# A change to a kernel

A Trainium2 kernel in raw Bass. Each change is traced through the code before it is run; then its result is given, and at the end why.

## The inputs

From the reference program:

~~~python
kernel_name = 'mk_perceiver_d4_seqx_r4_54b6b7'
~~~

The reference program's inputs, by name, type and shape:

~~~text
x: float32 [1, 128, 256]
ctx_1024: float32 [1, 12544, 256]
_lenS2: int32 [1]
mask_1x1xSxS2_if1: int32 [1, 1, 128, 12544]
L0_xattn_Wq: float32 [256, 256]
L0_xattn_Wk: float32 [256, 256]
L0_xattn_Wv: float32 [256, 256]
L0_xattn_gru_wi: float32 [768, 256]
L0_xattn_gru_wh: float32 [768, 256]
L0_xattn_gru_bi: float32 [768]
L0_xattn_gru_bh: float32 [768]
L0_xattn_slot_norm_w: float32 [256]
L0_xattn_input_norm_w: float32 [256]
L0_attn_qK: float32 [256, 256]
L0_attn_qV: float32 [256, 256]
L0_attn_kK: float32 [256, 256]
L0_attn_kV: float32 [256, 256]
L0_attn_vK: float32 [256, 256]
L0_attn_vV: float32 [256, 256]
L0_attn_pK: float32 [256, 256]
L0_attn_pV: float32 [256, 256]
L0_attn_fK: float32 [1024, 256]
L0_attn_fV: float32 [1024, 256]
L0_ffn_w_gate: float32 [768, 256]
L0_ffn_w_up: float32 [768, 256]
L0_ffn_w_down: float32 [256, 768]
L1_xattn_W: float32 [256, 256]
L1_xattn_b: float32 [256]
L1_attn_Wqkv: float32 [768, 256]
L1_attn_bqkv: float32 [768]
L1_attn_Wo: float32 [256, 256]
L1_attn_bo: float32 [256]
L1_ffn_Wg: float32 [256, 16]
L1_ffn_w1: float32 [16, 256, 1024]
L1_ffn_w2: float32 [16, 1024, 256]
L2_xattn_w_q: float32 [256, 256]
L2_xattn_w_k: float32 [256, 256]
L2_xattn_w_v: float32 [256, 256]
L2_xattn_w_o: float32 [256, 256]
L2_attn_Wq: float32 [256, 256]
L2_attn_Wk: float32 [256, 256]
L2_attn_Wv: float32 [256, 256]
L2_attn_Wb: float32 [256, 4]
L2_attn_conv_w_q: float32 [256, 4]
L2_attn_conv_w_k: float32 [256, 4]
L2_attn_conv_w_v: float32 [256, 4]
L2_attn_fir_short_w: float32 [4, 64, 5]
L2_attn_fir_long_w: float32 [4, 64, 64]
L2_attn_mlp_w1: float32 [272, 256]
L2_attn_mlp_b1: float32 [256]
L2_attn_mlp_w2: float32 [256, 4]
L2_attn_mlp_b2: float32 [4]
L2_attn_logit_temp: float32 [1]
L2_attn_conv_res_logit: float32 [4]
L2_attn_rms_w: float32 [64]
L2_attn_Wo: float32 [256, 256]
L2_ffn_wqkv: float32 [2, 256, 1536]
L2_ffn_q_scale: float32 [2, 64]
L2_ffn_k_scale: float32 [2, 64]
L2_ffn_wo: float32 [2, 512, 256]
L2_ffn_ln_g: float32 [2, 256]
L2_ffn_ln_b: float32 [2, 256]
L2_ffn_w1: float32 [2, 256, 1364]
L2_ffn_b1: float32 [2, 1364]
L2_ffn_w2: float32 [2, 682, 256]
L2_ffn_b2: float32 [2, 256]
L3_attn_Wq: float32 [256, 1024]
L3_attn_bq: float32 [1024]
L3_attn_Wkv: float32 [256, 256]
L3_attn_bkv: float32 [256]
L3_attn_Wo: float32 [1024, 256]
L3_ffn_t_emb: float32 [4, 256]
L3_ffn_sw1: float32 [256, 512]
L3_ffn_sb1: float32 [512]
L3_ffn_sw3: float32 [256, 512]
L3_ffn_sb3: float32 [512]
L3_ffn_sw2: float32 [512, 256]
L3_ffn_sb2: float32 [256]
L3_ffn_w1: float32 [8, 256, 256]
L3_ffn_b1: float32 [8, 256]
L3_ffn_w2: float32 [8, 256, 256]
L3_ffn_b2: float32 [8, 256]
~~~

## The kernel

This version passes the check below. Parts that the changes do not touch are left out, as marked.

~~~python
from contextlib import ExitStack
import numpy as np
import concourse.bass as bass
from concourse import mybir
ALU = mybir.AluOpType
ACT = mybir.ActivationFunctionType
F32 = mybir.dt.float32
BF16 = mybir.dt.bfloat16
I32 = mybir.dt.int32
X_AXIS = mybir.AxisListType.X
PSUM_BANK = 512
P = 128
D = 256
DC = D // P
CTX = 12544
TILE = 7
GROUP = TILE * P
GROUPS = CTX // GROUP
# ... lines 19 to 24 left out
class Stage:
# ... lines 26 to 30 left out
    def sb(self, name, shape, dt=F32):
        return self.mem.enter_context(self.nc.sbuf_tensor(f"{self.name}_{name}", shape, dt))
    def psum(self, name, banks=1):
        return self.mem.enter_context(self.nc.psum_tensor(f"{self.name}_{name}", [P, banks * PSUM_BANK], F32))
    def pack(self, dram, spec):
        buf = self.sb("weights", [P, sum(n for _, n in spec)])
        at, parts = 0, {}
        for name, n in spec:
            parts[name] = buf[:, at:at + n]
            at += n
# ... lines 41 to 52 left out
    def link(ins):
        count[0] += 1
        ins.then_inc(sem, 1)
        eng.wait_ge(sem, count[0])
    return link
def await_count(eng, sem, count):
    if not (isinstance(count, int) and count <= 0):
# ... lines 60 to 62 left out
def spread(ap, n):
    return ap.unsqueeze(2).to_broadcast([ap.shape[0], ap.shape[1], n])
def repeat(ap, n):
    return ap.unsqueeze(1).to_broadcast([ap.shape[0], n, ap.shape[1]])
def product(pe, out, pairs):
    for i, (lhs, rhs) in enumerate(pairs):
        last = pe.matmul(out, lhs, rhs, start=i == 0, stop=i == len(pairs) - 1)
    return last
def transposes(pe, out, src, ident, n):
    for c in range(n):
        last = pe.transpose(out[:, c, :], src[:, c * P:(c + 1) * P], ident)
    return last
def norm_buffers(st, tag):
    return st.sb(f"{tag}_stats", [P, 6]), st.sb(f"{tag}_mv", [P, 4])
def norm_vector(dve, link, st, tag, x, out, bufs, eps=LN_EPS):
# ... lines 78 to 82 left out
    link(dve.reciprocal(mv[:, 2:3], mv[:, 3:4]))
# ... lines 84 to 88 left out
def softmax_vector(dve, link, st, tag, src, e, small, scale, mask=None):
    heads, n = e.shape[1], e.shape[2]
    if mask is not None:
        link(dve.scalar_tensor_tensor(out=e, in0=src, scalar=scale, in1=repeat(mask, heads),
                                      op0=ALU.mult, op1=ALU.add))
        src = e
    link(dve.tensor_reduce(small[:, 0, :], src, X_AXIS, ALU.max))
    dve.tensor_tensor(e, src, spread(small[:, 0, :], n), ALU.subtract).then_inc(st(f"{tag}_shifted"), 1)
    dve.wait_ge(st(f"{tag}_exp"), 1)
    link(dve.tensor_reduce(small[:, 1, :], e, X_AXIS, ALU.add))
    link(dve.reciprocal(small[:, 0, :], small[:, 1, :]))
    dve.tensor_tensor(e, e, spread(small[:, 0, :], n), ALU.mult).then_inc(st(f"{tag}_probs"), 1)
    dve.wait_ge(st(f"{tag}_probs"), 1)
def softmax_scalar(act, st, tag, e, scale):
    act.wait_ge(st(f"{tag}_shifted"), 1)
    act.activation(e, e, ACT.Exp, scale=scale).then_inc(st(f"{tag}_exp"), 1)
def residual_vector(dve, st, x, add, ready):
    dve.wait_ge(st(ready), 1)
    dve.tensor_tensor(x, x, add, ALU.add).then_inc(st("residual"), 1)
    dve.wait_ge(st("residual"), 1)
SLOT_SPEC = [("wq", DC * D), ("wk", DC * D), ("wv", DC * D), ("wi", DC * 3 * D), ("wh", DC * 3 * D),
# ... lines 110 to 115 stand in the diff
        square = st.sb("square", [P, 2 * HALF, D])
        square_d = st.sb("square_d", [P, TILE - TILE // 2, D])
        ms = st.sb("ms", [P, GROUPS * TILE])
        rows = T["ctx_rows"]
        with nc.Block() as block:
            @block.sync
            def _(sp):
                def load(i, b, first=False):
                    group, tile = (i * 2 + b, i * (2 * TILE) + b * TILE) if first else \
                        (sp.snap(i * 2 + b), sp.snap(i * (2 * TILE) + b * TILE))
                    if not first:
                        sp.wait_ge(st(f"rows_in{b}"), i * 16)
                    sp.dma_start(K.ctx[:, bass.ds(tile, TILE), 0:D],
                                 rows[bass.ds(group, 1)].rearrange("o p t d -> p (o t) d")
                                 ).then_inc(st(f"rows_in{b}"), 16)
                load(0, 0, first=True)
                load(0, 1, first=True)
                with sp.Fori(1, GROUPS // 2) as i:
                    load(i, 0)
                    load(i, 1)
            @block.scalar
            def _(act):
                def squares(i, b, first=False):
# ... lines 139 to 141 left out
                    for t in range(HALF):
                        tile = i * (2 * TILE) + b * TILE + t
                        act.activation(square[:, b * HALF + t:b * HALF + t + 1, :], K.ctx[:, bass.ds(tile, 1), 0:D], ACT.Square,
                                       accum_out=ms[:, bass.ds(tile, 1)]).then_inc(st("ms_s"), 1)
                squares(0, 0, first=True)
                squares(0, 1, first=True)
                with act.Fori(1, GROUPS // 2) as i:
# ... lines 149 to 151 left out
                act.activation(K.ctx[:, :, D], ms[:, :], ACT.Sqrt).then_inc(st("rms"), 1)
            @block.vector
            def _(dve):
                def squares(i, b, first=False):
                    dve.wait_ge(st(f"rows_in{b}"), i * 16 + 16)
                    some = bass.ds(i * (2 * TILE) + b * TILE + HALF, TILE - HALF)
                    if not first:
                        dve.wait_ge(st("ms_d"), i * 2 + b)
                    dve.tensor_tensor(square_d[:, :], K.ctx[:, some, 0:D], K.ctx[:, some, 0:D], ALU.mult).then_inc(st("squared"), 1)
                    dve.wait_ge(st("squared"), i * 2 + b + 1)
                    dve.tensor_reduce(ms[:, some], square_d[:, :], X_AXIS, ALU.add).then_inc(st("ms_d"), 1)
                squares(0, 0, first=True)
                squares(0, 1)
                with dve.Fori(1, GROUPS // 2) as i:
                    squares(i, 0)
                    squares(i, 1)
                dve.wait_ge(st("ms_s"), GROUPS * HALF)
                dve.wait_ge(st("ms_d"), GROUPS)
                link = linked(dve, st("ms_mean"))
                link(dve.tensor_scalar(ms[:, :], ms[:, :], 1.0 / D, SLOT_EPS, ALU.mult, ALU.add))
                dve.wait_ge(st("rms"), 1)
                dve.reciprocal(K.rinv[:, :], K.ctx[:, :, D]).then_inc(st("rinv"), 1)
                dve.wait_ge(st("rinv"), 1)
def stage_slots(nc, K, T):
    with Stage(nc, "slots") as st:
        wbuf, W = st.pack(nc, SLOT_SPEC)
# ... lines 178 to 184 stand in the diff
        normedT = st.sb("normedT", [P, DC, P])
        qT = st.sb("qT", [P, DC, P])
        qkT = st.sb("qkT", [P, DC, P])
        pooled = st.sb("pooled", [P, D + 1])
        pooledT = st.sb("pooledT", [P, DC, P])
        updT = st.sb("updT", [P, DC, P])
        gate = st.sb("gate", [P, 2 * D])
# ... lines 192 to 294 stand in the diff
                    act.activation(cand[:, :], cand[:, :], ACT.Tanh).then_inc(st("cand"), 1)
            @block.vector
            def _(dve):
# ... lines 298 to 303 stand in the diff
                    dve.tensor_scalar(small[:, 1:2], small[:, 0:1], 1.0 / D, SLOT_EPS, ALU.mult, ALU.add).then_inc(st("ms"), 1)
                    dve.wait_ge(st("rms"), it + 1)
# ... lines 306 to 367 stand in the diff
                    link(dve.tensor_tensor(hcand[:, :], hcand[:, :], gate[:, 0:D], ALU.mult))
                    dve.tensor_tensor(cand[:, :], cand[:, :], hcand[:, :], ALU.add).then_inc(st("cand_in"), 1)
                    dve.wait_ge(st("cand"), it + 1)
                    link(dve.tensor_tensor(hcand[:, :], slots[:, :], cand[:, :], ALU.subtract))
                    link(dve.tensor_tensor(hcand[:, :], hcand[:, :], gate[:, D:2 * D], ALU.mult))
                    link(dve.tensor_tensor(slots[:, :], hcand[:, :], cand[:, :], ALU.add))
                link(dve.tensor_tensor(K.x, K.x, slots[:, :], ALU.add))
def probs_transposed(pe, st, tag, out, e, ident):
    pe.wait_ge(st(f"{tag}_probs"), 1)
    for h in range(e.shape[1]):
        last = pe.transpose(out[:, h, :], e[:, h, :], ident)
    last.then_inc(st(f"{tag}_probsT_mm"), 1)
PATT = [("kk", DC * D), ("kv", DC * D), ("qk", DC * D), ("qv", DC * D), ("vk", DC * D), ("vv", DC * D),
        ("pk", DC * D), ("pv", DC * D), ("fk", DC * 4 * D), ("fv", 4 * DC * D), ("head_mask", 8)]
HEADS16 = 16
HEAD16 = D // HEADS16
def stage_pattention(nc, K, T):
    with Stage(nc, "patt") as st:
        wbuf, W0 = st.pack(nc, PATT)
        W = {n: chunks(ap, 4 * D if n == "fk" else D) for n, ap in W0.items() if n != "head_mask"}
# ... lines 388 to 394 left out
        qT = st.sb("qT", [P, DC, P])
# ... lines 396 to 404 left out
        sc = st.psum("scores", 4)
        mm = st.psum("mm", 4)
        heads = sc[:, :].rearrange("p (h k) -> p h k", k=P)
        headsT = mm[:, :].rearrange("p (h k) -> p h k", k=P)
        s_of = {"k": sc[:, 0:D], "q": sc[:, 512:512 + D], "v": sc[:, 1024:1024 + D], "p": sc[:, 1536:1536 + D]}
        t_of = {n: mm[:, 512 * i:512 * i + D].rearrange("p (c k) -> p c k", k=P) for i, n in enumerate("kqvp")}
        hT_mm = mm[:, 1536:1536 + D].rearrange("p (c k) -> p c k", k=P)
        kT_mm = sc[:, 0:D].rearrange("p (c k) -> p c k", k=P)
        qT_mm = sc[:, 512:512 + D].rearrange("p (c k) -> p c k", k=P)
        v_mm = sc[:, 1024:1024 + D]
        o_mm, oT_mm = sc[:, 0:D], sc[:, 512:512 + D].rearrange("p (c k) -> p c k", k=P)
        p_mm = mm[:, 0:D]
        h2T_mm = mm[:, 512:512 + D].rearrange("p (c k) -> p c k", k=P)
        f_sc = sc[:, 0:4 * D]
        fT_mm = mm[:, 0:4 * D].rearrange("p (c k) -> p c k", k=P)
        f_mm = sc[:, 1536:1536 + D]
        with nc.Block() as block:
# ... lines 422 to 435 left out
            def _(pe):
# ... lines 437 to 445 left out
                for n, out in (("k", kT_mm), ("q", qT_mm)):
# ... lines 447 to 452 left out
                pe.wait_ge(st("qT"), 1)
                pe.wait_ge(st("v"), 1)
                pe.wait_ge(st("kblk"), 1)
                for c in range(DC):
                    for j in range(2):
                        last = pe.matmul(heads[:, 8 * c + 4 * j:8 * c + 4 * j + 4, :], qT[:, c], kblk[:, c, 4 * j:4 * j + 4, :],
# ... lines 459 to 485 left out
            def _(dve):
# ... lines 487 to 491 left out
                for n in "kqv":
                    dve.wait_ge(st(f"{n}_scores"), 1)
                    softmax_vector(dve, link, st, n, s_of[n].unsqueeze(1), e[n][:, :], small[:, :, 0:1], 1.0)
# ... lines 495 to 502 left out
                dve.wait_ge(st("qT_mm"), 1)
                dve.tensor_copy(qT[:, :], qT_mm).then_inc(st("qT"), 1)
# ... lines 505 to 530 left out
QFFN = 768
# ... lines 532 to 536 left out
def stage_quantised(nc, K, T):
    with Stage(nc, "quant") as st:
        wbuf, W = st.pack(nc, QUANT_SPEC)
# ... lines 540 to 549 left out
        gate = st.sb("gate", [P, QFFN])
# ... lines 551 to 567 left out
        with nc.Block() as block:
# ... lines 569 to 572 left out
            def _(act):
                norm_scalar(act, st, "ln", lnb)
                act.wait_ge(st("gate_ready"), 1)
                act.activation(sig[:, :], gate[:, :], ACT.Sigmoid).then_inc(st("sigmoid"), 1)
            @block.gpsimd
            def _(pool):
                for i in range(5):
                    pool.wait_ge(st("row_max"), i + 1)
                    pool.partition_all_reduce(small[:, 1:2], small[:, 0:1], P,
                                              bass.bass_isa.ReduceOp.max).then_inc(st("all_max"), 1)
            @block.tensor
            def _(pe):
# ... lines 585 to 595 left out
                for mm, wT, done in ((mm_up, upT, "up_mm"), (mm_gate, gateT, "gate_mm")):
                    for a, b in ((0, 512), (512, QFFN)):
                        last = product(pe, mm[:, a:b], [(hT[:, c], wT[:, c, a:b]) for c in range(DC)])
                    last.then_inc(st(done), 1)
# ... lines 600 to 604 left out
            def _(dve):
                link = linked(dve, st("vector_step"))
                def quantise(n, x, src, signal):
                    dve.tensor_reduce(small[:, 0:1], src, X_AXIS, ALU.max, apply_absolute_value=True).then_inc(st("row_max"), 1)
# ... lines 609 to 623 left out
                dve.tensor_tensor(blocks, blocks, spread(bmax[:, :], QBLOCK), ALU.mult).then_inc(st("weights_q"), 1)
# ... lines 625 to 645 left out
class CtxAttention:
    def __init__(self, st, K, T, scale, qT, pad=None, load_rows=False):
        self.load_rows = load_rows
        self.st, self.K, self.T, self.scale, self.qT, self.pad = st, K, T, scale, qT, pad
        self.ctxT = st.sb("ctxT", [P, 2, DC, GROUP])
# ... lines 651 to 654 left out
        scores = st.psum("scores", 4)
        self.sc = [scores[:, b * 1024:b * 1024 + GROUP] for b in range(2)]
        self.turned = st.psum("turned", 2)
        self.eT_mm = self.turned[:, 0:GROUP].rearrange("p (t k) -> p t k", k=P)
        self.at = st.psum("attended", 1)[:, 0:D]
    def sync(self, sp):
        st = self.st
        def load(i, b, first=False):
            group = i * 2 + b
            if not first:
                group, done = sp.snap(i * 2 + b), sp.snap(i + 0)
                sp.wait_ge(st(f"scored{b}"), done)
            sp.dma_start(self.ctxT[:, b], self.T["ctxT"][bass.ds(group, 1)].rearrange("o p c m -> p (o c) m")
                         ).then_inc(st(f"ctxT_in{b}"), 16)
            if self.load_rows:
                tile = i * (2 * TILE) + b * TILE
                if not first:
                    tile, before = sp.snap(tile), sp.snap(i * 16)
                    sp.wait_ge(st(f"rows_in{b}"), before)
                sp.dma_start(self.K.ctx[:, bass.ds(tile, TILE), 0:D], self.T["ctx_rows"][bass.ds(group, 1)].rearrange("o p t d -> p (o t) d")
                             ).then_inc(st(f"rows_in{b}"), 16)
        load(0, 0, first=True)
        load(0, 1, first=True)
# ... lines 678 to 680 left out
    def tensor(self, pe):
        st, K = self.st, self.K
        ctxT, e, eT = self.ctxT, self.e, self.eT
        def score(i, b, first=False):
            pe.wait_ge(st(f"ctxT_in{b}"), i * 16 + 16)
            if not first:
                pe.wait_ge(st(f"exp{b}"), i)
            for lo, hi in ((0, KEYS_A), (KEYS_A, GROUP)):
                last = product(pe, self.sc[b][:, lo:hi], [(self.qT[:, c], ctxT[:, b, c, lo:hi]) for c in range(DC)])
            last.then_inc(st(f"scored{b}"), 1)
        def turn(i, b, first=False):
            pe.wait_ge(st(f"exp{b}"), i + 1)
# ... lines 693 to 697 left out
        def attend(i, b, first=False):
            if self.load_rows:
                pe.wait_ge(st(f"rows_in{b}"), i * 16 + 16)
            pe.wait_ge(st("turned"), i * 4 + 2 * b + 2)
            if not first:
                pe.wait_ge(st("added"), i * 2 + b)
            for t in range(TILE):
                last = pe.matmul(self.at.unsqueeze(1), eT[:, b, t], K.ctx[:, bass.ds(i * (2 * TILE) + b * TILE + t, 1), 0:D],
                                 start=t == 0, stop=t == TILE - 1)
            last.then_inc(st("attended"), 1)
        score(0, 0, first=True)
        score(0, 1, first=True)
        turn(0, 0, first=True)
        attend(0, 0, first=True)
# ... lines 712 to 720 left out
    def scalar(self, act):
        st = self.st
        def exponentials(i, b, first=False):
            act.wait_ge(st("shift"), i * 2 + b + 1)
            src = self.sc[b] if self.pad is None else self.e[:, b]
            if not first:
                act.wait_ge(st("turned_mm"), i * 2 + b - 1)
            run = self.run[:, b]
            act.activation(self.e[:, b], src, ACT.Exp, bias=run[:, 1:2], scale=self.scale if self.pad is None else 1.0,
                           accum_out=run[:, 4:5]).then_inc(st(f"exp{b}"), 1)
            act.activation(run[:, 3:4], run[:, 2:3], ACT.Exp).then_inc(st("decay"), 1)
# ... lines 732 to 734 left out
        exponentials(0, 0, first=True)
        turned(0, 0)
        exponentials(0, 1, first=True)
# ... lines 738 to 743 left out
    def vector(self, dve):
        st, acc, run = self.st, self.acc, self.run
        sem, count = st("flash_step"), [0]
        limit = scale_of_max = -1.0 if self.pad is not None else -self.scale
        def maximum(i, b, first=False):
            n = (i * 2 + b) * STEPS
            new, old = run[:, b], run[:, 1 - b]
            dve.wait_ge(st(f"scored{b}"), i + 1)
            if not first:
                dve.wait_ge(st("added"), i * 2 + b - 1)
            src = self.sc[b]
            if self.pad is not None:
                keypos, start = self.pad
                if not first:
                    dve.wait_ge(st(f"exp{b}"), i)
# ... lines 759 to 766 left out
            dve.tensor_reduce(new[:, 5:6], src, X_AXIS, ALU.max).then_inc(sem, 1)
# ... lines 768 to 781 left out
        def add(i, b):
            dve.wait_ge(st("decay"), i * 2 + b + 1)
            dve.wait_ge(st("attended"), i * 2 + b + 1)
            dve.scalar_tensor_tensor(out=acc[:, D:D + 1], in0=acc[:, D:D + 1], scalar=run[:, b, 3:4], in1=run[:, b, 4:5],
                                     op0=ALU.mult, op1=ALU.add).then_inc(st("added_sum"), 1)
            dve.scalar_tensor_tensor(out=acc[:, 0:D], in0=acc[:, 0:D], scalar=run[:, b, 3:4], in1=self.at,
                                     op0=ALU.mult, op1=ALU.add).then_inc(st("added"), 1)
            dve.wait_ge(st("added_sum"), i * 2 + b + 1)
            dve.wait_ge(st("added"), i * 2 + b + 1)
# ... lines 791 to 793 left out
        maximum(0, 0, first=True)
        dve.wait_ge(st("shift"), 1)
        turned(0, 0)
        maximum(0, 1, first=True)
# ... lines 798 to 810 left out
        dve.reciprocal(run[:, 0, 6:7], acc[:, D:D + 1]).then_inc(st("rsum"), 1)
        dve.wait_ge(st("rsum"), 1)
        dve.tensor_scalar(acc[:, 0:D], acc[:, 0:D], run[:, 0, 6:7], None, ALU.mult).then_inc(st("pooled"), 1)
        dve.wait_ge(st("pooled"), 1)
PADDED_SPEC = [("w", DC * D), ("b", D), ("keypos", GROUP), ("qpos", 1)]
def stage_padded_xattn(nc, K, T):
    with Stage(nc, "padded") as st:
        wbuf, W = st.pack(nc, PADDED_SPEC)
# ... lines 819 to 826 left out
        mm = st.psum("mm", 1)
        mmT = mm[:, 0:D].rearrange("p (c k) -> p c k", k=P)
        with nc.Block() as block:
# ... lines 830 to 839 left out
            def _(pe):
                pe.wait_ge(st("ln_done"), 1)
                transposes(pe, mmT, h, K.ident, DC).then_inc(st("hT_mm"), 1)
                pe.wait_ge(st("hT"), 1)
                flash.tensor(pe)
                pe.wait_ge(st("pooled"), 1)
                transposes(pe, mmT, flash.acc, K.ident, DC).then_inc(st("oT_mm"), 1)
# ... lines 847 to 850 left out
            def _(dve):
# ... lines 852 to 854 left out
                dve.tensor_copy(hT[:, :], mmT).then_inc(st("hT"), 1)
# ... lines 856 to 864 left out
                dve.tensor_copy(oT[:, :], mmT).then_inc(st("oT"), 1)
                link(dve.tensor_tensor(K.x, K.x, W["b"], ALU.add))
                residual_vector(dve, st, K.x, mm[:, D:2 * D], "y_mm")
def stage_plain_xattn(nc, K, T):
    with Stage(nc, "plain") as st:
# ... lines 870 to 873 left out
        mm = st.psum("mm", 1)
        mmT = mm[:, 0:D].rearrange("p (c k) -> p c k", k=P)
        with nc.Block() as block:
# ... lines 877 to 884 left out
            def _(pe):
                pe.wait_ge(st("ln_done"), 1)
                transposes(pe, mmT, h, K.ident, DC).then_inc(st("hT_mm"), 1)
# ... lines 888 to 890 left out
            def _(dve):
# ... lines 892 to 894 left out
                dve.tensor_copy(hT[:, :], mmT).then_inc(st("hT"), 1)
# ... lines 896 to 899 left out
def stage_folded_attention(nc, K, T):
    with Stage(nc, "folded") as st:
        wbuf, W = st.pack(nc, FOLD_SPEC)
# ... lines 903 to 908 left out
        qT = st.sb("qT", [P, DC, P])
# ... lines 910 to 917 left out
        sc = st.psum("scores", 4)
        mm = st.psum("mm", 4)
# ... lines 920 to 927 left out
        with nc.Block() as block:
# ... lines 929 to 946 left out
            def _(pe):
# ... lines 948 to 957 left out
                last.then_inc(st("qkT_mm"), 1)
# ... lines 959 to 975 left out
            def _(dve):
# ... lines 977 to 985 left out
                dve.wait_ge(st("qkT_mm"), 1)
# ... lines 987 to 1003 left out
RING = 4
def stage_experts(nc, K, T):
    with Stage(nc, "moe") as st:
        wbuf, W = st.pack(nc, MOE_SPEC)
# ... lines 1008 to 1027 left out
        mm, mm2 = st.psum("mm", 1), st.psum("mm2", 1)
        mmT = mm[:, 0:D].rearrange("p (c k) -> p c k", k=P)
# ... lines 1030 to 1040 left out
        with nc.Block() as block:
            @block.sync
            def _(sp):
                sp.dma_start(wbuf[:, :], T["w_moe"]).then_inc(st("weights"), 16)
                def load(e, b):
                    at = e
                    if not isinstance(e, int):
                        at, done = sp.snap(e), sp.snap(e - RING + 1)
                        sp.wait_ge(st("hid_mm"), done)
                    sp.dma_start(w1[:, b], T["moe_w1"][bass.ds(at, 1)].rearrange("o (c p) f -> p (o c) f", p=P)
                                 ).then_inc(st(f"w1_in{b}"), 16)
                    if not isinstance(e, int):
                        sp.wait_ge(st("res_mm"), done)
                    sp.dma_start(w2[:, b], T["moe_w2"][bass.ds(at, 1)].rearrange("o (c p) f -> p (o c) f", p=P)
                                 ).then_inc(st(f"w2_in{b}"), 16)
# ... lines 1056 to 1062 left out
            def _(pe):
# ... lines 1064 to 1097 left out
                def step(i, b):
# ... lines 1099 to 1112 left out
                    if not (isinstance(i, int) and e < 2):
                        two = (i, b - 2) if b > 1 else (i - 1, RING + b - 2)
# ... lines 1115 to 1186 left out
def stage_cross_heads(nc, K, T):
    with Stage(nc, "cross") as st:
        wbuf, W = st.pack(nc, CROSS_SPEC)
        wq, wk, wv, wo = (chunks(W[n], D) for n in ("wq", "wk", "wv", "wo"))
        ctxT = st.sb("ctxT", [P, DC, GROUP])
# ... lines 1192 to 1204 left out
        top = st.sb("top", [P, HEADS16])
# ... lines 1206 to 1211 left out
        sc = st.psum("scores", 4)
        turned = st.psum("turned", 2)[:, 0:GROUP].rearrange("p (t k) -> p t k", k=P)
        mm = st.psum("mm", 1)
        attended = [bank[:, 0:6 * (HEAD16 + 1)].rearrange("p (a s d) -> p a s d", a=2, s=3)
                    for bank in (st.psum("attended", 1), mm)]
        mmT = mm[:, 0:D].rearrange("p (c k) -> p c k", k=P)
        SCALE = HEAD16 ** -0.5
        def scores(a):
# ... lines 1220 to 1233 left out
        with nc.Block() as block:
            @block.sync
            def _(sp):
                sp.dma_start(wbuf[:, :], T["w_cross"]).then_inc(st("weights"), 16)
                def load(g, first=False):
                    at = g
                    if not first:
                        at, keys_done = sp.snap(g + 0), sp.snap(g * 8)
                        sp.wait_ge(st("projected"), keys_done)
                    sp.dma_start(ctxT[:, :], T["ctxT"][bass.ds(at, 1)].rearrange("o p c m -> p (o c) m")
                                 ).then_inc(st("ctxT_in"), 16)
                    if not first:
                        mask_done = sp.snap(g + 0)
                        sp.wait_ge(st("mask"), mask_done)
                    sp.dma_start(mask_int[:, :], T["mask"][bass.ds(at, 1)].rearrange("o p m -> p (o m)")
                                 ).then_inc(st("mask_in"), 16)
# ... lines 1250 to 1253 left out
            def _(pool):
# ... lines 1255 to 1261 left out
                def group(g, par, first, last):
# ... lines 1263 to 1273 left out
            def _(pe):
# ... lines 1275 to 1278 left out
                qT_mm = mm[:, D:2 * D].rearrange("p (c k) -> p c k", k=P)
# ... lines 1280 to 1305 left out
                def attend(g, par, j, a):
                    m = g * HEADS16 + 2 * j + a
                    hd, out = 2 * j + a, attended[j % 2][:, a]
                    parts = ((top_half(eT[:, j % 2, a]), ("copied",)), (top_half(rest[:, j % 2, a]), ("rest",)),
                             (third[:, j % 2, a], ("third",)))
                    await_count(pe, st("added"), g * PAIRS16 + j - 1)
                    if j == 0 and a == 0:
                        pe.wait_ge(st("values_third"), g + 1)
                    for n, (part, signals) in enumerate(parts):
                        for signal in signals:
                            pe.wait_ge(st(signal), m + 1)
                        for t in range(TILE):
                            v = values[:, bass.ds(par * TILE + t, 1), hd, 0:3 - n, :].rearrange("p o s d -> p (o s) d")
                            last = pe.matmul(out[:, 0:3 - n], part[:, t], top_half(v),
                                             start=n == 0 and t == 0, stop=n == 2 and t == TILE - 1, skip_group_check=True)
                    last.then_inc(st("attended"), 1)
                def group(g, par, first, last):
                    def score(j, a):
                        await_count(pe, st(f"masked{a}"), g * PAIRS16 + j)
                        hd = 2 * j + a
                        for lo, hi in ((0, KEYS_A), (KEYS_A, GROUP)):
                            last = pe.matmul(scores(a)[:, lo:hi].unsqueeze(1), qblk[:, hd // 8, hd % 8],
                                             keysT[:, bass.ds(par * DC + hd // 8, 1), lo:hi], start=True, stop=True)
                        last.then_inc(st(f"scored{a}"), 1)
# ... lines 1330 to 1364 left out
            def _(act):
# ... lines 1366 to 1377 left out
                def group(g, par, first, last):
                    def exponentials(j, a):
                        act.wait_ge(st("shift"), g * PAIRS16 + j + 1)
                        rows = s[:, j % 2, a]
                        act.activation(rows, rows, ACT.Exp, bias=run[:, j, 3, a:a + 1], scale=SCALE).then_inc(st(f"exp{a}"), 1)
# ... lines 1383 to 1402 left out
            def _(dve):
# ... lines 1404 to 1427 left out
                def add(g, j):
                    n = g * PAIRS16 + j
                    mine = acc[:, 2 * j:2 * j + 2]
                    dve.wait_ge(st("decay"), n + 1)
                    dve.tensor_tensor(mine, mine, spread(run[:, j, 4], HEAD16 + 1), ALU.mult).then_inc(st("add_step"), 1)
                    dve.wait_ge(st("attended"), g * HEADS16 + 2 * j + 2)
                    dve.tensor_reduce(new[:, :], attended[j % 2].rearrange("p a s d -> p a d s"), X_AXIS, ALU.add).then_inc(st("add_step"), 1)
                    dve.wait_ge(st("add_step"), n * 2 + 2)
                    dve.tensor_tensor(mine, mine, new[:, :], ALU.add).then_inc(st("added"), 1)
                    dve.wait_ge(st("added"), n + 1)
                def group(g, par, first, last):
# ... lines 1439 to 1503 left out
def stage_delta(nc, K, T):
    with Stage(nc, "delta") as st:
        wbuf, W = st.pack(nc, DELTA_SPEC)
# ... lines 1507 to 1540 left out
        probs = st.sb("probs", [P, HEADS4, 4])
# ... lines 1542 to 1550 left out
        def two(ap):
            return ap.rearrange("p (c k) -> p c k", k=P)
        heads_of = lambda ap: ap.rearrange("p (h d) -> p h d", d=HEAD64)
        with nc.Block() as block:
# ... lines 1555 to 1558 left out
            def _(pe):
# ... lines 1560 to 1582 left out
                qT, kT, kbT = T3[:, 0], T3[:, 1], T3[:, 2]
                for hd in range(HEADS4):
                    rows = slice(HEAD64 * (hd % 2), HEAD64 * (hd % 2) + HEAD64)
                    at, c = slice(hd * P, (hd + 1) * P), hd // 2
# ... lines 1587 to 1782 left out
IC = INNER // P
# ... lines 1784 to 1790 left out
def stage_local(nc, K, T):
    with Stage(nc, "local") as st:
        wbuf, W = st.pack(nc, LOCAL_SPEC)
        rbuf = st.sb("rotary", [P, sum(n for _, n in ROTARY_SPEC)])
        at, R = 0, {}
# ... lines 1796 to 1806 left out
        qkT = st.sb("qkT", [P, 2, IC, P])
# ... lines 1808 to 1819 left out
        mm = [st.psum(f"mm{i}", 1) for i in range(2)]
        three = lambda ap: ap.rearrange("p (c k) -> p c k", k=P)
        with nc.Block() as block:
# ... lines 1823 to 1895 left out
            def _(dve):
# ... lines 1897 to 1900 left out
                for n in range(LAYERS):
# ... lines 1902 to 1912 left out
                    both = big[0][:, :].rearrange("p (h d) -> p h d", d=HEAD64)
# ... lines 1914 to 1927 left out
                    dve.tensor_copy(qkT[:, :].rearrange("p a c k -> p (a c) k"), three(big[2][:, :])).then_inc(st("qkT"), 1)
# ... lines 1929 to 1961 left out
MQA_HEADS = 8
MQA_SPEC = [("wq", DC * MQA_HEADS * P), ("wkv", DC * 2 * P), ("bq", MQA_HEADS), ("bk", 1), ("bv", P), ("peT", P),
            ("wo", MQA_HEADS * D)]
def stage_mqa(nc, K, T):
    with Stage(nc, "mqa") as st:
        wbuf, W = st.pack(nc, MQA_SPEC)
        wq, wkv, wo = chunks(W["wq"], MQA_HEADS * P), chunks(W["wkv"], 2 * P), chunks(W["wo"], D)
        h = st.sb("h", [P, D])
        hT = st.sb("hT", [P, DC, P])
        qT = st.sb("qT", [P, MQA_HEADS, P])
# ... lines 1972 to 1979 left out
        mm = st.psum("mm", 1)
# ... lines 1981 to 2037 left out
        wbuf, W = st.pack(nc, HASH_SPEC)
# ... lines 2039 to 2052 left out
        mm, mm_s1, mm_s3 = st.psum("mm", 1), st.psum("mm_s1", 1), st.psum("mm_s3", 1)
# ... lines 2054 to 2141 left out
def layouts(a):
# ... lines 2143 to 2147 left out
    ctx = a["ctx_1024"].reshape(GROUPS, TILE, P, D)
# ... lines 2149 to 2152 left out
        wq=in_chunks(g("Wq").T), wk=in_chunks(g("Wk")), wv=in_chunks(g("Wv").T), wi=in_chunks(g("gru_wi").T),
        wh=in_chunks(g("gru_wh").T), bi=on_all(g("gru_bi")), bh=on_all(g("gru_bh")),
# ... lines 2155 to 2179 left out
        wq=in_chunks(g("Wq")), wk=in_chunks(g("Wk")), wv=in_chunks(g("Wv")), wb=in_chunks(g("Wb")),
# ... lines 2181 to 2218 left out
def perceiver(nc, T, out):
    keep = ExitStack()
    with keep:
        def sb(name, shape, dt=F32):
            return keep.enter_context(nc.sbuf_tensor(name, shape, dt))
        K = Kept()
        out_written = nc.alloc_semaphore(name="out_written")
        K.x = sb("x_kept", [P, D])[:, :]
        consts = sb("consts", [P, 3 * P])
        K.ident, K.causal, K.before = (consts[:, i * P:(i + 1) * P] for i in range(3))
# ... lines 2229 to 2257 left out
    T = {}
    for name, a in arrays.items():
        T[name] = nc.dram_tensor(f"in_{name}", a.shape, mybir.dt.from_np(a.dtype), kind="ExternalInput").ap()
    out = nc.dram_tensor("out_0", (P, D), F32, kind="ExternalOutput").ap()
    for name, shape in SCRATCH.items():
        T[name] = nc.dram_tensor(name, shape, F32, kind="Internal").ap()
# ... lines 2264 to 2266 left out
~~~

## The check

Each version is built for the chip and then run in the instruction-level simulator with its race detector on. The run must end, and the outputs must be finite and agree with the reference within bounds. A version can fail by a data race, a semaphore race, a deadlock, NaN or inf, wrong values, a read of memory that it has not written, or a refusal by the build. The simulator fills memory that was never written with NaN and refuses most reads of bytes that still belong to an earlier tile.

## Change 1, to the kernel above

~~~diff
--- before.py
+++ after.py
@@ -110,6 +110,8 @@
              ("bi", 3 * D), ("bh", 3 * D), ("slot_w", D), ("in_w", DC)]
 SLOT_ITERS = 3
 SLOT_EPS = 1e-6
+SLOT_LAG = 2
+HELD = SLOT_LAG + 1
 def stage_context(nc, K, T, name="load"):
     with Stage(nc, name) as st:
         HALF = TILE // 2
@@ -178,7 +180,7 @@
         wq, wk, wv = (chunks(W[n], D) for n in ("wq", "wk", "wv"))
         wi, wh = chunks(W["wi"], 3 * D), chunks(W["wh"], 3 * D)
         ctxT = st.sb("ctxT", [P, 2, DC, GROUP])
-        probs = st.sb("probs", [P, 2, TILE, P])
+        probs = st.sb("probs", [P, HELD, TILE, P])
         slots = st.sb("slots", [P, D])
         normed = st.sb("normed", [P, D])
         slotsT = st.sb("slotsT", [P, DC, P])
@@ -192,103 +194,102 @@
         cand = st.sb("cand", [P, D])
         hcand = st.sb("hcand", [P, D])
         small = st.sb("small", [P, 8])
-        rg = st.sb("rg", [P, 2, 4, TILE])
+        top = st.sb("top", [P, HELD, TILE])
+        bias = st.sb("bias", [P, HELD, TILE])
+        total = st.sb("total", [P, HELD, TILE])
+        weight = st.sb("weight", [P, HELD, TILE])
         lnb = norm_buffers(st, "ln")
         scores = st.psum("scores", 4)
         attended = st.psum("attended", 2)
         mm = st.psum("mm", 2)
+        two = lambda ap: ap.rearrange("p (c k) -> p c k", k=P)
         sc = [scores[:, b * 1024:b * 1024 + GROUP].rearrange("p (t k) -> p t k", k=P) for b in range(2)]
         at = [attended[:, b * 512:b * 512 + D + 1] for b in range(2)]
-        mmT = mm[:, 0:512].rearrange("p (a c k) -> p a c k", a=2, k=P)
+        slotsT_mm, normedT_mm = two(mm[:, 0:D]), two(mm[:, D:2 * D])
+        qT_mm, qkT_mm = two(mm[:, 512:512 + D]), two(mm[:, 512 + D:1024])
+        pooledT_mm, updT_mm = two(scores[:, 0:D]), two(scores[:, 512:512 + D])
         rz, hn, inn = mm[:, 0:512], mm[:, 512:768], mm[:, 768:1024]
-        PAIRS = GROUPS // 2
+        def tiles(g):
+            return slice(g * TILE, (g + 1) * TILE)
         with nc.Block() as block:
             @block.sync
             def _(sp):
                 sp.dma_start(wbuf[:, :], T["w_slots"]).then_inc(st("weights"), 16)
-                def load(i, n, b, first=False):
-                    if first:
-                        group = i * 2 + b
-                    else:
-                        group, done = sp.snap(i * 2 + b), sp.snap(n)
-                        sp.wait_ge(st(f"scored{b}"), done)
-                    sp.dma_start(ctxT[:, b], T["ctxT"][bass.ds(group, 1)].rearrange("o p c m -> p (o c) m")
-                                 ).then_inc(st(f"ctxT_in{b}"), 16)
-                for it in range(SLOT_ITERS):
-                    load(0, it * PAIRS, 0, first=it == 0)
-                    load(0, it * PAIRS, 1, first=it == 0)
-                    with sp.Fori(1, PAIRS) as i:
-                        load(i, i + it * PAIRS, 0)
-                        load(i, i + it * PAIRS, 1)
+                for n in range(SLOT_ITERS * GROUPS):
+                    g, b = n % GROUPS, n % 2
+                    if n >= 2:
+                        sp.wait_ge(st("scored"), n - 1)
+                    sp.dma_start(ctxT[:, b], T["ctxT"][g:g + 1].rearrange("o p c m -> p (o c) m")).then_inc(st(f"ctxT_in{b}"), 16)
             @block.tensor
             def _(pe):
+                def score(n):
+                    b = n % 2
+                    pe.wait_ge(st(f"ctxT_in{b}"), (n // 2) * 16 + 16)
+                    if n >= 2:
+                        pe.wait_ge(st("exp"), n - 1)
+                    for t in range(TILE):
+                        last = product(pe, sc[b][:, t], [(ctxT[:, b, c, t * P:(t + 1) * P], qkT[:, c]) for c in range(DC)])
+                    last.then_inc(st("scored"), 1)
+                def attend(n):
+                    g, b = n % GROUPS, n % 2
+                    pe.wait_ge(st("probs"), n + 1)
+                    if n >= 2:
+                        pe.wait_ge(st("added"), n - 1)
+                    for t in range(TILE):
+                        last = pe.matmul(at[b], probs[:, n % HELD, t], K.ctx[:, g * TILE + t, :], start=t == 0, stop=t == TILE - 1)
+                    last.then_inc(st("attended"), 1)
                 pe.wait_ge(st("weights"), 16)
                 for it in range(SLOT_ITERS):
                     pe.wait_ge(st("normed"), it + 1)
-                    transposes(pe, mmT[:, 0], slots, K.ident, DC)
-                    transposes(pe, mmT[:, 1], normed, K.ident, DC).then_inc(st("slotsT_mm"), 1)
+                    transposes(pe, normedT_mm, normed, K.ident, DC).then_inc(st("normedT_mm"), 1)
+                    transposes(pe, slotsT_mm, slots, K.ident, DC).then_inc(st("slotsT_mm"), 1)
                     pe.wait_ge(st("normedT"), it + 1)
                     for c in range(DC):
-                        last = product(pe, mmT[:, 0, c], [(wq[:, k, c * P:(c + 1) * P], normedT[:, k]) for k in range(DC)])
+                        last = product(pe, qT_mm[:, c], [(wq[:, k, c * P:(c + 1) * P], normedT[:, k]) for k in range(DC)])
                     last.then_inc(st("q_mm"), 1)
                     pe.wait_ge(st("qT"), it + 1)
                     for c in range(DC):
-                        last = product(pe, mmT[:, 1, c], [(wk[:, k, c * P:(c + 1) * P], qT[:, k]) for k in range(DC)])
+                        last = product(pe, qkT_mm[:, c], [(wk[:, k, c * P:(c + 1) * P], qT[:, k]) for k in range(DC)])
                     last.then_inc(st("qk_mm"), 1)
                     pe.wait_ge(st("qkT"), it + 1)
-                    def score(n, b, first=False):
-                        pe.wait_ge(st(f"ctxT_in{b}"), n * 16 + 16)
-                        if not first:
-                            pe.wait_ge(st(f"exp{b}"), n)
-                        for t in range(TILE):
-                            last = product(pe, sc[b][:, t], [(ctxT[:, b, c, t * P:(t + 1) * P], qkT[:, c]) for c in range(DC)])
-                        last.then_inc(st(f"scored{b}"), 1)
-                    def attend(i, n, b):
-                        pe.wait_ge(st(f"probs{b}"), n + 1)
-                        if not (isinstance(n, int) and n == 0):
-                            pe.wait_ge(st(f"added{b}"), n)
-                        for t in range(TILE):
-                            last = pe.matmul(at[b].unsqueeze(1), probs[:, b, t],
-                                             K.ctx[:, bass.ds(i * (2 * TILE) + b * TILE + t, 1), :],
-                                             start=t == 0, stop=t == TILE - 1)
-                        last.then_inc(st(f"attended{b}"), 1)
-                    n0 = it * PAIRS
-                    score(n0, 0, first=it == 0)
-                    score(n0, 1, first=it == 0)
-                    attend(0, n0, 0)
-                    with pe.Fori(1, PAIRS) as i:
-                        score(i + n0, 0)
-                        attend(i - 1, i - 1 + n0, 1)
-                        score(i + n0, 1)
-                        attend(i, i + n0, 0)
-                    attend(PAIRS - 1, PAIRS - 1 + n0, 1)
+                    for g in range(GROUPS + SLOT_LAG):
+                        n = it * GROUPS + g
+                        if g < GROUPS:
+                            score(n)
+                        if g >= SLOT_LAG:
+                            attend(n - SLOT_LAG)
+                    pe.wait_ge(st("slotsT"), it + 1)
+                    product(pe, hn, [(slotsT[:, k], wh[:, k, 2 * D:]) for k in range(DC)])
+                    for k in range(DC):
+                        pe.matmul(rz, slotsT[:, k], wh[:, k, 0:2 * D], start=k == 0, stop=False)
                     pe.wait_ge(st("pooled"), it + 1)
-                    transposes(pe, mmT[:, 0], pooled, K.ident, DC).then_inc(st("pooledT_mm"), 1)
+                    transposes(pe, pooledT_mm, pooled, K.ident, DC).then_inc(st("pooledT_mm"), 1)
                     pe.wait_ge(st("pooledT"), it + 1)
                     for c in range(DC):
-                        last = product(pe, mmT[:, 1, c], [(wv[:, k, c * P:(c + 1) * P], pooledT[:, k]) for k in range(DC)])
+                        last = product(pe, updT_mm[:, c], [(wv[:, k, c * P:(c + 1) * P], pooledT[:, k]) for k in range(DC)])
                     last.then_inc(st("upd_mm"), 1)
                     pe.wait_ge(st("updT"), it + 1)
-                    both = [(updT[:, k], wi[:, k, :]) for k in range(DC)] + [(slotsT[:, k], wh[:, k, :]) for k in range(DC)]
-                    product(pe, rz, [(a, w[:, 0:2 * D]) for a, w in both])
-                    product(pe, inn, [(a, w[:, 2 * D:]) for a, w in both[:DC]])
-                    product(pe, hn, [(a, w[:, 2 * D:]) for a, w in both[DC:]]).then_inc(st("gates_mm"), 1)
+                    for k in range(DC):
+                        last = pe.matmul(rz, updT[:, k], wi[:, k, 0:2 * D], start=False, stop=k == DC - 1)
+                    last.then_inc(st("rz_mm"), 1)
+                    product(pe, inn, [(updT[:, k], wi[:, k, 2 * D:]) for k in range(DC)]).then_inc(st("gates_mm"), 1)
             @block.scalar
             def _(act):
                 norm_scalar(act, st, "ln", lnb)
+                def exponentials(n):
+                    g, b, a = n % GROUPS, n % 2, n % HELD
+                    act.wait_ge(st("bias"), n + 1)
+                    for t in range(TILE):
+                        last = act.activation(probs[:, a, t], sc[b][:, t], ACT.Exp, bias=bias[:, a, t:t + 1],
+                                              scale=K.rinv[:, g * TILE + t:g * TILE + t + 1], accum_out=total[:, a, t:t + 1])
+                    last.then_inc(st("exp"), 1)
                 for it in range(SLOT_ITERS):
                     act.wait_ge(st("ms"), it + 1)
                     act.activation(small[:, 2:3], small[:, 1:2], ACT.Sqrt).then_inc(st("rms"), 1)
-                    def exponentials(n):
-                        for b in range(2):
-                            act.wait_ge(st(f"bias{b}"), n + 1)
-                            for t in range(TILE):
-                                last = act.activation(probs[:, b, t], sc[b][:, t], ACT.Exp, bias=rg[:, b, 1, t:t + 1],
-                                                      scale=rg[:, b, 0, t:t + 1], accum_out=rg[:, b, 2, t:t + 1])
-                            last.then_inc(st(f"exp{b}"), 1)
-                    exponentials(it * PAIRS)
-                    with act.Fori(1, PAIRS) as i:
-                        exponentials(i + it * PAIRS)
+                    for g in range(GROUPS):
+                        if g >= HELD:
+                            act.wait_ge(st("attended"), it * GROUPS + g - HELD + 1)
+                        exponentials(it * GROUPS + g)
                     act.wait_ge(st("gates_in"), it + 1)
                     act.activation(gate[:, :], gate[:, :], ACT.Sigmoid).then_inc(st("gates"), 1)
                     act.wait_ge(st("cand_in"), it + 1)
@@ -298,6 +299,25 @@
                 link = linked(dve, st("vector_step"))
                 norm_vector(dve, link, st, "ln", K.x, slots[:, :], lnb)
                 dve.wait_ge(st("weights"), 16)
+                def maxima(n):
+                    g, b, a = n % GROUPS, n % 2, n % HELD
+                    dve.wait_ge(st("scored"), n + 1)
+                    dve.tensor_reduce(top[:, a], sc[b], X_AXIS, ALU.max).then_inc(st("top"), 1)
+                    dve.wait_ge(st("top"), n + 1)
+                    dve.scalar_tensor_tensor(out=bias[:, a], in0=top[:, a], scalar=-1.0, in1=K.rinv[:, tiles(g)],
+                                             op0=ALU.mult, op1=ALU.mult).then_inc(st("bias"), 1)
+                def normalise(n):
+                    g, a = n % GROUPS, n % HELD
+                    dve.wait_ge(st("exp"), n + 1)
+                    dve.reciprocal(top[:, a], total[:, a]).then_inc(st("weight_step"), 1)
+                    dve.wait_ge(st("weight_step"), 2 * n + 1)
+                    dve.tensor_tensor(weight[:, a], top[:, a], K.rinv[:, tiles(g)], ALU.mult).then_inc(st("weight_step"), 1)
+                    dve.wait_ge(st("weight_step"), 2 * n + 2)
+                    dve.tensor_tensor(probs[:, a], probs[:, a], spread(weight[:, a], P), ALU.mult).then_inc(st("probs"), 1)
+                def add(n):
+                    dve.wait_ge(st("attended"), n + 1)
+                    dve.tensor_tensor(pooled[:, :], pooled[:, :], at[n % 2], ALU.add).then_inc(st("added"), 1)
+                    dve.wait_ge(st("added"), n + 1)
                 link(dve.tensor_tensor(W["bi"][:, 0:2 * D], W["bi"][:, 0:2 * D], W["bh"][:, 0:2 * D], ALU.add))
                 for it in range(SLOT_ITERS):
                     link(dve.tensor_tensor_reduce(normed[:, :], slots[:, :], slots[:, :], 1.0, 0.0, ALU.mult, ALU.add, small[:, 0:1]))
@@ -306,62 +326,37 @@
                     link(dve.reciprocal(small[:, 3:4], small[:, 2:3]))
                     dve.scalar_tensor_tensor(out=normed[:, :], in0=slots[:, :], scalar=small[:, 3:4], in1=W["slot_w"],
                                              op0=ALU.mult, op1=ALU.mult).then_inc(st("normed"), 1)
+                    dve.wait_ge(st("normedT_mm"), it + 1)
+                    dve.tensor_copy(normedT[:, :], normedT_mm).then_inc(st("normedT"), 1)
                     dve.wait_ge(st("slotsT_mm"), it + 1)
-                    dve.tensor_copy(slotsT[:, :], mmT[:, 0])
-                    dve.tensor_copy(normedT[:, :], mmT[:, 1]).then_inc(st("normedT"), 1)
+                    dve.tensor_copy(slotsT[:, :], slotsT_mm).then_inc(st("slotsT"), 1)
+                    link(dve.memset(pooled[:, :], 0.0))
                     dve.wait_ge(st("q_mm"), it + 1)
-                    dve.tensor_copy(qT[:, :], mmT[:, 0]).then_inc(st("qT"), 1)
+                    dve.tensor_copy(qT[:, :], qT_mm).then_inc(st("qT"), 1)
                     dve.wait_ge(st("qk_mm"), it + 1)
                     for c in range(DC):
-                        last = dve.tensor_scalar(qkT[:, c], mmT[:, 1, c], W["in_w"][:, c:c + 1], D ** -0.5, ALU.mult, ALU.mult)
+                        last = dve.tensor_scalar(qkT[:, c], qkT_mm[:, c], W["in_w"][:, c:c + 1], D ** -0.5, ALU.mult, ALU.mult)
                     last.then_inc(st("qkT"), 1)
-                    link(dve.memset(pooled[:, :], 0.0))
-                    n0 = it * PAIRS
-                    def maxima(i, b):
-                        dve.wait_ge(st(f"scored{b}"), i + n0 + 1)
-                        dve.tensor_reduce(rg[:, b, 3], sc[b], X_AXIS, ALU.max).then_inc(st("max_step"), 1)
-                        dve.tensor_copy(rg[:, b, 0], K.rinv[:, bass.ds(i * (2 * TILE) + b * TILE, TILE)]).then_inc(st("max_step"), 1)
-                        dve.wait_ge(st("max_step"), (i + n0) * 4 + 2 * b + 2)
-                        dve.scalar_tensor_tensor(out=rg[:, b, 1], in0=rg[:, b, 3], scalar=-1.0, in1=rg[:, b, 0],
-                                                 op0=ALU.mult, op1=ALU.mult).then_inc(st(f"bias{b}"), 1)
-                    def normalise(i, b):
-                        dve.wait_ge(st(f"exp{b}"), i + n0 + 1)
-                        dve.reciprocal(rg[:, b, 3], rg[:, b, 2]).then_inc(st("norm_step"), 1)
-                        dve.wait_ge(st("norm_step"), (i + n0) * 4 + 2 * b + 1)
-                        dve.tensor_tensor(rg[:, b, 2], rg[:, b, 3], rg[:, b, 0], ALU.mult).then_inc(st("norm_step"), 1)
-                        dve.wait_ge(st("norm_step"), (i + n0) * 4 + 2 * b + 2)
-                        dve.tensor_tensor(probs[:, b], probs[:, b], spread(rg[:, b, 2], P), ALU.mult).then_inc(st(f"probs{b}"), 1)
-                    def add(i, b):
-                        dve.wait_ge(st(f"attended{b}"), i + n0 + 1)
-                        dve.tensor_tensor(pooled[:, :], pooled[:, :], at[b], ALU.add).then_inc(st(f"added{b}"), 1)
-                    maxima(0, 0)
-                    maxima(0, 1)
-                    normalise(0, 0)
-                    normalise(0, 1)
-                    add(0, 0)
-                    with dve.Fori(1, PAIRS) as i:
-                        maxima(i, 0)
-                        dve.wait_ge(st("added0"), i + n0)
-                        add(i - 1, 1)
-                        normalise(i, 0)
-                        maxima(i, 1)
-                        dve.wait_ge(st("added1"), i + n0)
-                        add(i, 0)
-                        normalise(i, 1)
-                    dve.wait_ge(st("added0"), PAIRS + n0)
-                    add(PAIRS - 1, 1)
-                    dve.wait_ge(st("added1"), PAIRS + n0)
+                    for g in range(GROUPS + 1 + SLOT_LAG):
+                        n = it * GROUPS + g
+                        if g < GROUPS:
+                            maxima(n)
+                        if 1 <= g <= GROUPS:
+                            normalise(n - 1)
+                        if g >= 1 + SLOT_LAG:
+                            add(n - 1 - SLOT_LAG)
                     link(dve.tensor_scalar(small[:, 4:5], pooled[:, D:D + 1], SLOT_EPS, None, ALU.add))
                     link(dve.reciprocal(small[:, 5:6], small[:, 4:5]))
                     dve.tensor_scalar(pooled[:, 0:D], pooled[:, 0:D], small[:, 5:6], None, ALU.mult).then_inc(st("pooled"), 1)
                     dve.wait_ge(st("pooledT_mm"), it + 1)
                     for c in range(DC):
-                        last = dve.tensor_scalar(pooledT[:, c], mmT[:, 0, c], W["in_w"][:, c:c + 1], None, ALU.mult)
+                        last = dve.tensor_scalar(pooledT[:, c], pooledT_mm[:, c], W["in_w"][:, c:c + 1], None, ALU.mult)
                     last.then_inc(st("pooledT"), 1)
                     dve.wait_ge(st("upd_mm"), it + 1)
-                    dve.tensor_copy(updT[:, :], mmT[:, 1]).then_inc(st("updT"), 1)
+                    dve.tensor_copy(updT[:, :], updT_mm).then_inc(st("updT"), 1)
+                    dve.wait_ge(st("rz_mm"), it + 1)
+                    dve.tensor_tensor(gate[:, :], rz, W["bi"][:, 0:2 * D], ALU.add).then_inc(st("gates_in"), 1)
                     dve.wait_ge(st("gates_mm"), it + 1)
-                    dve.tensor_tensor(gate[:, :], rz, W["bi"][:, 0:2 * D], ALU.add).then_inc(st("gates_in"), 1)
                     link(dve.tensor_tensor(hcand[:, :], hn, W["bh"][:, 2 * D:], ALU.add))
                     link(dve.tensor_tensor(cand[:, :], inn, W["bi"][:, 2 * D:], ALU.add))
                     dve.wait_ge(st("gates"), it + 1)
~~~

### Trace

1. The diff in order.
   - New constants `SLOT_LAG = 2`, `HELD = 3`.
   - `probs` grows from 2 to HELD slots; `rg` is replaced by `top`, `bias`, `total`, `weight`, each [P, 3, 7].
   - PSUM views: `slotsT_mm`, `normedT_mm` in `mm` 0:512; `qT_mm`, `qkT_mm` in `mm` 512:1024; `pooledT_mm`, `updT_mm` in `scores`.
   - sync: an unrolled load loop with one `scored` semaphore.
   - tensor: global n, lagged `attend`, reordered transposes, early `hn` and `rz`, new `rz_mm`.
   - scalar: `exponentials` by n, guarded by `attended`.
   - vector: `maxima`, `normalise`, `add` by n; split copies with `normedT_mm`, `slotsT_mm`, `slotsT`; an earlier memset; `rz` read at `rz_mm`.

2. Space and shapes. GROUPS = 12544 / 896 = 14, so n runs 0..41; 14 is even, so n % 2 matches g % 2. `probs` adds 3584 bytes per partition and the small tensors about 112 net, which is small growth. `at[b]` is [P, 257] in one bank. `K.ctx[:, g * TILE + t, :]` is [P, 257]; `spread(weight[:, a], P)` is [P, 7, 128], as `probs[:, a]`. PSUM stays at 4 + 2 + 2 banks. The new scale operand `K.rinv[...]` is a [P, 1] SBUF column, legal for an ACTIVATE, and the context stage wrote it.

3. Loads. `if n >= 2: sp.wait_ge(st("scored"), n - 1)`. For n = 2 it waits for 1, score(0). For n = 41 it waits for 40, score(39), the same buffer. `score` waits `(n // 2) * 16 + 16`: 16 for n = 0, 32 for n = 2, 336 for n = 41. Can two loads on one `ctxT_in{b}` be in flight? Load n waits for score(n-2), which itself waited for load n-2, so no.

4. Score slots. score(n) waits `exp` >= n - 1, so exp(n-2) has finished reading `sc[b]`. maxima(n-2) read it too, but exp(n-2) waited on `bias` n-1, which follows that reduce. At n = 14, the wait for 13 covers exp(12). Between iterations `scores` also holds `pooledT_mm` (bank 0) and `updT_mm` (bank 1); PE waits `pooledT` and `updT` before going on, so DVE's reads of them end first. Their first writes follow `pooled`, after all exps. Closed.

5. Three-slot ring. exp(n) overwrites `probs[n % 3]`, last read by attend(n-3); the wait `it * GROUPS + g - HELD + 1` is n - 2, hence attend(n-3) complete: g = 3 waits 1, g = 13 waits 11. For g < 3 in a later iteration the wait is skipped; does anything order slot reuse at n = 14 (slot 2, last used by n = 11)? ACT waits `bias` 15, and DVE posts it only after add(13) waited for `attended` 14. Closed. `total` and `bias` slots: normalise(n-3) waited `exp` and finished its reciprocal before maxima(n). `top` is rewritten by normalise(n) only after `exp` n+1, which follows the `bias` op that read it. `weight[a]` at normalise(n) follows add(n-3), which implies attend(n-3), which waited on the `probs` product reading it.

6. Deadlock check. At g PE does score(g), attend(g-2), needing normalise(g-2), which DVE does in trip g-1, and `added` for group g-4, also in trip g-1. exp(g) needs attend(g-3), PE's trip g-1. DVE's add(g-3) needs the same one. For g = 3: add(0) waits `attended` 1, from PE trip 2, which needs `probs` 1 from DVE trip 1. The last trips, g = 14 and 15 for PE and up to 16 for DVE, drain groups 12 and 13. No cycle.

7. Gates. `hn` is written to `mm` bank 1 and the first half of `rz` to bank 0 after `pe.wait_ge(st("slotsT"), it + 1)`. Does another `first_mm` in bank 0 hit the open `rz` group? Between its halves PE writes `scores` only, so its bits survive. `inn` starts in bank 1 after `hn` is complete; clearing bits leaves `hn`'s data. DVE reads `rz` (bank 0) at `rz_mm` while PE writes `inn` (bank 1): different banks. Then `gates_mm` precedes the reads of `hn` and `inn`. Closed.

8. q and qk. `q_mm` to bank 1; DVE copies it and posts `qT` before PE writes `qkT_mm` in the same bank. PE's `normedT` wait covers only the first copy, but q goes to bank 1 while `slotsT_mm` sits in bank 0. Closed there. The memset of `pooled` follows the previous iteration's `pooledT_mm` wait.

9. The transposes:
   `transposes(pe, normedT_mm, normed, K.ident, DC).then_inc(st("normedT_mm"), 1)`
   `transposes(pe, slotsT_mm, slots, K.ident, DC).then_inc(st("slotsT_mm"), 1)`
   `normedT_mm` is `mm[:, 256:512]` and `slotsT_mm` is `mm[:, 0:256]`; 512 fp32 fill one 2 KiB bank, so both lie in `mm` bank 0, all four quadrants. DVE does `dve.wait_ge(st("normedT_mm"), it + 1)` and then `dve.tensor_copy(normedT[:, :], normedT_mm)`. Is anything placed between that read and PE's two slots transposes? PE does not wait between the two `transposes` calls; its next wait, `normedT`, comes after both. DVE waits for `slotsT_mm` only after issuing the copy. The earlier code put one increment after all four transposes, and DVE read only afterwards; that ordering is gone. The columns are disjoint, but the Trainium skill's PSUM page says a TensorE write and a VectorE access to one bank × quadrant collide even at disjoint columns, raising `PSUM_COLLISION`, and asks for guards by bank.

10. Timing. The semaphore fires when the second normed transpose completes, and PE has the slots transposes queued right behind it, so DVE's copy begins with PE writes to the bank unfinished or at least unordered. It occurs at it = 0, before any score, and again in each iteration.

11. Weighing: rings, counts and gates all close. The one access nothing orders is the DVE read of `normedT_mm` against PE's write of `slotsT_mm` in bank 0, met early in the slots stage. The data itself would probably be right, so the expected first failure is a race report on that PSUM bank.

Verdict before the run: it fails with a data race (chance of passing: 9 in 100).

### Result

The version failed with a data race.

~~~text
PsumBankConflict: PSUM bank conflict (core 0): DVE READ(slots_mm) and the earlier PE WRITE(slots_mm) both use PSUM bank 6, partitions 0-31, and nothing orders them: the earlier instruction is PE instruction #4 and engine DVE is only synchronized with PE instructions through #2.
Prior Instruction I-425 :  PE Matmult out=[dt.float32@slots_mm_set+128:[[1024, 128], [1, 128]]] in=[dt.float32@consts_set:[[384, 128], [1, 128]], dt.float32@slots_slots_set+128:[[256, 128], [1, 128]]] start_tensor_calc=True stop_tensor_calc=True is_transpose=True tile_size=(128, 128) tile_position=(0, 0)  update:S[slots_slotsT_mm]++1
Current Instruction I-1983 : DVE TensorCopy wait:S[slots_normedT_mm]>=1 out=[dt.float32@slots_normedT_set:[[256, 128], [1, 256]]] in=[dt.float32@slots_mm_set+256:[[1024, 128], [1, 256]]]  update:S[slots_normedT]++1
~~~

## Trying a fix

Steps 9 and 10 found it: DVE I-1983, synchronized through PE #2, reads `normedT_mm` while PE #4, I-425, writes `slotsT_mm`, both in PSUM bank 6. One repair is separate banks; `scores` column 1024 suits, whereas `mm` bank 1 would meet the q matmuls.

~~~diff
--- before.py
+++ after.py
@@ -206,5 +206,5 @@
         sc = [scores[:, b * 1024:b * 1024 + GROUP].rearrange("p (t k) -> p t k", k=P) for b in range(2)]
         at = [attended[:, b * 512:b * 512 + D + 1] for b in range(2)]
-        slotsT_mm, normedT_mm = two(mm[:, 0:D]), two(mm[:, D:2 * D])
+        slotsT_mm, normedT_mm = two(scores[:, 1024:1024 + D]), two(mm[:, D:2 * D])
         qT_mm, qkT_mm = two(mm[:, 512:512 + D]), two(mm[:, 512 + D:1024])
         pooledT_mm, updT_mm = two(scores[:, 0:D]), two(scores[:, 512:512 + D])
~~~

The slots transposes now write the third bank of `scores`, so the normed copy shares no bank with them. The new risk is reuse: score(1) overwrites that bank only after `qkT`, posted behind the slots copy, and later iterations reach the transposes after `pooled` and `normed`, behind every exp. PSUM size is unchanged. A fault hidden later in the new rings remains possible, but their counts close. Chance of passing: 88 in 100.

The patched version passed the check.

The run confirms that the patched version passes the check with the split copies kept; it was not run on a chip. The patch cures the fault by separating banks and adds no wait. It gives up nothing of the change. Separate banks are not the only repair: moving `dve.wait_ge(st("slotsT_mm"), it + 1)` ahead of the normed copy would also order the accesses, but would give up the early copy.

## Why change 1 failed

The Trainium skill's PSUM page decides the case: a TensorE write and a VectorE read of one bank and quadrant at the same time raise `PSUM_COLLISION`, even at disjoint columns. Before the change, one increment after all four transposes protected both copies. On a chip, the unrepaired read could put wrong data in `normedT`; this was not run.

The trace in hindsight. The verdict was right, and steps 9 and 10 decided it: the bank shared by two views, and a VectorE wait that covers only the first pair of transposes. The remark in step 11 that the data would probably be right was not tested by the run, and for a chip the PSUM page speaks against it, since colliding reads mostly return wrong data. The recount agrees: 336 for n = 41 in `score`, 11 for g = 13 in the ring, 40 for load 41. The ring, deadlock and gate checks in steps 5 to 7 are supported, in the simulator, by the patched version, which changes only the placement of `slotsT_mm`.

To carry over. When one increment after several TensorE writes is split so that VectorE or ScalarE may read earlier, check that no remaining write lands in a bank and quadrant being read, even at other columns, unless a wait orders the two.
